# Window-attention softmax: max subtraction and row sums moved from the Vector engine into per-head Scalar-engine Exp activations, with matching changes to buffers and semaphores

A Trainium2 kernel in raw Bass, reviewed for correctness before it was run.

## The reference

~~~python
import numpy as np
import jax
import jax.numpy as jnp
def _softmax(x, axis=-1):
    return jax.nn.softmax(x, axis=axis)
def _gelu(x):
    return jax.nn.gelu(x, approximate=True)
def _silu(x):
    return jax.nn.silu(x)
def _sigmoid(x):
    return jax.nn.sigmoid(x)
def _layernorm(x, axis=-1, eps=1e-05):
    m = jnp.mean(x, axis=axis, keepdims=True)
    v = jnp.var(x, axis=axis, keepdims=True)
    return (x - m) / jnp.sqrt(v + eps)
def _scatter_add(tgt, idx, src, axis=0):
    return tgt.at[idx].add(src)
def _segment_sum(src, seg, n):
    return jax.ops.segment_sum(src, seg, n)
kernel_name = 'mk_macaron_d1_jaxref_r8_7cb82f'
def setup_inputs(seed: int=0):
    np.random.seed(seed)
    _w = jnp.asarray
    def _L0_attn_setup():
        import jax, jax.numpy as jnp
        import numpy as np
        DIM = 128
        HEADS = 16
        HIDDEN = 512
        EPS_ATTN = 1e-06
        EPS_LN = 1e-05
        def layer_norm(x, g, b):
            mu = jnp.mean(x, axis=-1, keepdims=True)
            var = jnp.var(x, axis=-1, keepdims=True)
            return (x - mu) * jax.lax.rsqrt(var + EPS_LN) * g + b
        key = jax.random.key(seed)
        ks = jax.random.split(key, 8)
        s = 0.02
        return {'x': jax.random.normal(ks[0], (4, 512, DIM), jnp.float32), 'norm1_g': jnp.ones((DIM,), jnp.float32), 'norm1_b': jnp.zeros((DIM,), jnp.float32), 'qkv_w': jax.random.normal(ks[1], (3 * DIM, DIM), jnp.float32) * s, 'proj_w': jax.random.normal(ks[2], (DIM, DIM), jnp.float32) * s, 'proj_b': jnp.zeros((DIM,), jnp.float32), 'norm2_g': jnp.ones((DIM,), jnp.float32), 'norm2_b': jnp.zeros((DIM,), jnp.float32), 'fc1_w': jax.random.normal(ks[3], (HIDDEN, DIM), jnp.float32) * s, 'fc1_b': jnp.zeros((HIDDEN,), jnp.float32), 'fc2_w': jax.random.normal(ks[4], (DIM, HIDDEN), jnp.float32) * s, 'fc2_b': jnp.zeros((DIM,), jnp.float32)}
    _L0_attn_in = _L0_attn_setup()
    def _L0_ffn_setup():
        import jax, jax.numpy as jnp
        import numpy as np
        DIM = 128
        DEPTH = 6
        HEADS = 16
        DIM_HEAD = 64
        WINDOW = 32
        INNER = HEADS * DIM_HEAD
        DIM_INNER = int(DIM * 4 * 2 / 3)
        QK_SCALE = 8.0
        def shift_tokens(t):
            a, s = jnp.split(t, 2, -1)
            s = jnp.pad(s, ((0, 0), (1, 0), (0, 0)))[:, :-1]
            return jnp.concatenate([a, s], -1)
        def l2norm(t):
            return t / jnp.maximum(jnp.linalg.norm(t, axis=-1, keepdims=True), 1e-12)
        def rotate_half(x):
            x1, x2 = jnp.split(x, 2, -1)
            return jnp.concatenate([-x2, x1], -1)
        def rotary_tables(n):
            half = jnp.arange(0, DIM_HEAD, 2, dtype=jnp.float32)
            inv_freq = 1.0 / 10000.0 ** (half / DIM_HEAD)
            t = jnp.arange(n, dtype=jnp.float32)
            freqs = t[:, None] * inv_freq[None, :]
            freqs = jnp.concatenate([freqs, freqs], -1)
            base_scale = (half + 0.4 * DIM_HEAD) / (1.4 * DIM_HEAD)
            power = (t - n // 2) / (WINDOW // 2)
            scale = base_scale[None, :] ** power[:, None]
            scale = jnp.concatenate([scale, scale], -1)
            return (freqs, scale)
        def local_attention(q, k, v):
            b, h, n, d = q.shape
            w = WINDOW
            nw = n // w
            bq = q.reshape(b, h, nw, w, d)
            bk = k.reshape(b, h, nw, w, d)
            bv = v.reshape(b, h, nw, w, d)
            def look(t):
                p = jnp.pad(t, ((0, 0), (0, 0), (1, 0), (0, 0), (0, 0)))
                return jnp.concatenate([p[:, :, :nw], p[:, :, 1:]], axis=3)
            bk2, bv2 = (look(bk), look(bv))
            seq = jnp.arange(n).reshape(nw, w)
            seq_p = jnp.pad(seq, ((1, 0), (0, 0)), constant_values=-1)
            jt = jnp.concatenate([seq_p[:nw], seq_p[1:]], axis=1)
            it = seq[:, :, None]
            jb = jt[:, None, :]
            mask = (it < jb) | (it > jb + w) | (jb == -1)
            sim = jnp.einsum('bhwie,bhwje->bhwij', bq, bk2) * QK_SCALE
            sim = jnp.where(mask, -jnp.finfo(sim.dtype).max, sim)
            attn = jax.nn.softmax(sim, -1)
            out = jnp.einsum('bhwij,bhwje->bhwie', attn, bv2)
            return out.reshape(b, h, n, d)
        def attn_layer(x, Wqkv, qs, ksc, Wo):
            b, n, _ = x.shape
            qkv = x @ Wqkv
            q, k, v = jnp.split(qkv, 3, -1)
            sh = lambda t: t.reshape(b, n, HEADS, DIM_HEAD).transpose(0, 2, 1, 3)
            q, k, v = (sh(q), sh(k), sh(v))
            q = l2norm(q) * qs
            k = l2norm(k) * ksc
            freqs, scale = rotary_tables(n)
            cos, sin = (jnp.cos(freqs), jnp.sin(freqs))
            q = q * cos * scale + rotate_half(q) * sin * scale
            inv = 1.0 / scale
            k = k * cos * inv + rotate_half(k) * sin * inv
            out = local_attention(q, k, v)
            out = out.transpose(0, 2, 1, 3).reshape(b, n, INNER)
            return out @ Wo
        def ffn_layer(x, g, bln, W1, b1, W2, b2):
            mu = x.mean(-1, keepdims=True)
            var = ((x - mu) ** 2).mean(-1, keepdims=True)
            xn = (x - mu) / jnp.sqrt(var + 1e-05) * g + bln
            hg = xn @ W1 + b1
            a, gate = jnp.split(hg, 2, -1)
            return a * jax.nn.gelu(gate, approximate=False) @ W2 + b2
        key = jax.random.key(seed)
        ks = jax.random.split(key, 8)
        B, N = (2, 256)
        init = lambda k, shape: jax.random.normal(k, shape, jnp.float32) * 0.02
        return {'x': jax.random.normal(ks[0], (B, N, DIM), jnp.float32), 'Wqkv': init(ks[1], (DEPTH, DIM, 3 * INNER)), 'q_scale': jnp.ones((DEPTH, DIM_HEAD), jnp.float32), 'k_scale': jnp.ones((DEPTH, DIM_HEAD), jnp.float32), 'Wo': init(ks[2], (DEPTH, INNER, DIM)), 'ln_g': jnp.ones((DEPTH, DIM), jnp.float32), 'ln_b': jnp.zeros((DEPTH, DIM), jnp.float32), 'W1': init(ks[3], (DEPTH, DIM, 2 * DIM_INNER)), 'b1': jnp.zeros((DEPTH, 2 * DIM_INNER), jnp.float32), 'W2': init(ks[4], (DEPTH, DIM_INNER, DIM)), 'b2': jnp.zeros((DEPTH, DIM), jnp.float32)}
    _L0_ffn_in = _L0_ffn_setup()
    _d = {'L0_attn_x': _L0_attn_in['x'], 'L0_attn_norm1_g': _L0_attn_in['norm1_g'], 'L0_attn_norm1_b': _L0_attn_in['norm1_b'], 'L0_attn_qkv_w': _L0_attn_in['qkv_w'], 'L0_attn_proj_w': _L0_attn_in['proj_w'], 'L0_attn_proj_b': _L0_attn_in['proj_b'], 'L0_attn_norm2_g': _L0_attn_in['norm2_g'], 'L0_attn_norm2_b': _L0_attn_in['norm2_b'], 'L0_attn_fc1_w': _L0_attn_in['fc1_w'], 'L0_attn_fc1_b': _L0_attn_in['fc1_b'], 'L0_attn_fc2_w': _L0_attn_in['fc2_w'], 'L0_attn_fc2_b': _L0_attn_in['fc2_b'], 'L0_ffn_Wqkv': _L0_ffn_in['Wqkv'], 'L0_ffn_q_scale': _L0_ffn_in['q_scale'], 'L0_ffn_k_scale': _L0_ffn_in['k_scale'], 'L0_ffn_Wo': _L0_ffn_in['Wo'], 'L0_ffn_ln_g': _L0_ffn_in['ln_g'], 'L0_ffn_ln_b': _L0_ffn_in['ln_b'], 'L0_ffn_W1': _L0_ffn_in['W1'], 'L0_ffn_b1': _L0_ffn_in['b1'], 'L0_ffn_W2': _L0_ffn_in['W2'], 'L0_ffn_b2': _L0_ffn_in['b2']}
    _x0 = _d['L0_attn_x']
    _d['L0_attn_x'] = jax.random.normal(jax.random.fold_in(jax.random.key(seed), 1), (1, 2048, 128), dtype=_x0.dtype)
    del _x0
    return _d
def reference(L0_attn_x, L0_attn_norm1_g, L0_attn_norm1_b, L0_attn_qkv_w, L0_attn_proj_w, L0_attn_proj_b, L0_attn_norm2_g, L0_attn_norm2_b, L0_attn_fc1_w, L0_attn_fc1_b, L0_attn_fc2_w, L0_attn_fc2_b, L0_ffn_Wqkv, L0_ffn_q_scale, L0_ffn_k_scale, L0_ffn_Wo, L0_ffn_ln_g, L0_ffn_ln_b, L0_ffn_W1, L0_ffn_b1, L0_ffn_W2, L0_ffn_b2):
    def _L0_attn_ref(x, norm1_g, norm1_b, qkv_w, proj_w, proj_b, norm2_g, norm2_b, fc1_w, fc1_b, fc2_w, fc2_b):
        import jax, jax.numpy as jnp
        import numpy as np
        DIM = 128
        HEADS = 16
        HIDDEN = 512
        EPS_ATTN = 1e-06
        EPS_LN = 1e-05
        def layer_norm(x, g, b):
            mu = jnp.mean(x, axis=-1, keepdims=True)
            var = jnp.var(x, axis=-1, keepdims=True)
            return (x - mu) * jax.lax.rsqrt(var + EPS_LN) * g + b
        B, N, C = x.shape
        H = HEADS
        d = C // H
        h = layer_norm(x, norm1_g, norm1_b)
        qkv = jnp.einsum('bnc,oc->bno', h, qkv_w)
        qkv = qkv.reshape(B, N, 3, H, d)
        q = jnp.transpose(qkv[:, :, 0], (0, 2, 1, 3))
        k = jnp.transpose(qkv[:, :, 1], (0, 2, 1, 3))
        v = jnp.transpose(qkv[:, :, 2], (0, 2, 1, 3))
        q = jax.nn.elu(q) + 1.0
        k = jax.nn.elu(k) + 1.0
        kv = jnp.einsum('bhnd,bhne->bhde', k, v)
        ksum = jnp.sum(k, axis=2)
        z = 1.0 / (jnp.einsum('bhnd,bhd->bhn', q, ksum) + EPS_ATTN)
        attn_out = jnp.einsum('bhnd,bhde->bhne', q, kv) * z[..., None]
        attn_out = jnp.transpose(attn_out, (0, 2, 1, 3)).reshape(B, N, C)
        attn_out = jnp.einsum('bnc,oc->bno', attn_out, proj_w) + proj_b
        x = x + attn_out
        h = layer_norm(x, norm2_g, norm2_b)
        h = jax.nn.gelu(jnp.einsum('bnc,hc->bnh', h, fc1_w) + fc1_b, approximate=False)
        h = jnp.einsum('bnh,ch->bnc', h, fc2_w) + fc2_b
        return x + h
    def _L0_ffn_ref(x, Wqkv, q_scale, k_scale, Wo, ln_g, ln_b, W1, b1, W2, b2):
        import jax, jax.numpy as jnp
        import numpy as np
        DIM = 128
        DEPTH = 6
        HEADS = 16
        DIM_HEAD = 64
        WINDOW = 32
        INNER = HEADS * DIM_HEAD
        DIM_INNER = int(DIM * 4 * 2 / 3)
        QK_SCALE = 8.0
        def shift_tokens(t):
            a, s = jnp.split(t, 2, -1)
            s = jnp.pad(s, ((0, 0), (1, 0), (0, 0)))[:, :-1]
            return jnp.concatenate([a, s], -1)
        def l2norm(t):
            return t / jnp.maximum(jnp.linalg.norm(t, axis=-1, keepdims=True), 1e-12)
        def rotate_half(x):
            x1, x2 = jnp.split(x, 2, -1)
            return jnp.concatenate([-x2, x1], -1)
        def rotary_tables(n):
            half = jnp.arange(0, DIM_HEAD, 2, dtype=jnp.float32)
            inv_freq = 1.0 / 10000.0 ** (half / DIM_HEAD)
            t = jnp.arange(n, dtype=jnp.float32)
            freqs = t[:, None] * inv_freq[None, :]
            freqs = jnp.concatenate([freqs, freqs], -1)
            base_scale = (half + 0.4 * DIM_HEAD) / (1.4 * DIM_HEAD)
            power = (t - n // 2) / (WINDOW // 2)
            scale = base_scale[None, :] ** power[:, None]
            scale = jnp.concatenate([scale, scale], -1)
            return (freqs, scale)
        def local_attention(q, k, v):
            b, h, n, d = q.shape
            w = WINDOW
            nw = n // w
            bq = q.reshape(b, h, nw, w, d)
            bk = k.reshape(b, h, nw, w, d)
            bv = v.reshape(b, h, nw, w, d)
            def look(t):
                p = jnp.pad(t, ((0, 0), (0, 0), (1, 0), (0, 0), (0, 0)))
                return jnp.concatenate([p[:, :, :nw], p[:, :, 1:]], axis=3)
            bk2, bv2 = (look(bk), look(bv))
            seq = jnp.arange(n).reshape(nw, w)
            seq_p = jnp.pad(seq, ((1, 0), (0, 0)), constant_values=-1)
            jt = jnp.concatenate([seq_p[:nw], seq_p[1:]], axis=1)
            it = seq[:, :, None]
            jb = jt[:, None, :]
            mask = (it < jb) | (it > jb + w) | (jb == -1)
            sim = jnp.einsum('bhwie,bhwje->bhwij', bq, bk2) * QK_SCALE
            sim = jnp.where(mask, -jnp.finfo(sim.dtype).max, sim)
            attn = jax.nn.softmax(sim, -1)
            out = jnp.einsum('bhwij,bhwje->bhwie', attn, bv2)
            return out.reshape(b, h, n, d)
        def attn_layer(x, Wqkv, qs, ksc, Wo):
            b, n, _ = x.shape
            qkv = x @ Wqkv
            q, k, v = jnp.split(qkv, 3, -1)
            sh = lambda t: t.reshape(b, n, HEADS, DIM_HEAD).transpose(0, 2, 1, 3)
            q, k, v = (sh(q), sh(k), sh(v))
            q = l2norm(q) * qs
            k = l2norm(k) * ksc
            freqs, scale = rotary_tables(n)
            cos, sin = (jnp.cos(freqs), jnp.sin(freqs))
            q = q * cos * scale + rotate_half(q) * sin * scale
            inv = 1.0 / scale
            k = k * cos * inv + rotate_half(k) * sin * inv
            out = local_attention(q, k, v)
            out = out.transpose(0, 2, 1, 3).reshape(b, n, INNER)
            return out @ Wo
        def ffn_layer(x, g, bln, W1, b1, W2, b2):
            mu = x.mean(-1, keepdims=True)
            var = ((x - mu) ** 2).mean(-1, keepdims=True)
            xn = (x - mu) / jnp.sqrt(var + 1e-05) * g + bln
            hg = xn @ W1 + b1
            a, gate = jnp.split(hg, 2, -1)
            return a * jax.nn.gelu(gate, approximate=False) @ W2 + b2
        for i in range(DEPTH):
            x = attn_layer(shift_tokens(x), Wqkv[i], q_scale[i], k_scale[i], Wo[i]) + x
            x = ffn_layer(shift_tokens(x), ln_g[i], ln_b[i], W1[i], b1[i], W2[i], b2[i]) + x
        return x
    x = L0_attn_x
    x = x + 0.5 * _L0_ffn_ref(_layernorm(x, axis=-1), L0_ffn_Wqkv, L0_ffn_q_scale, L0_ffn_k_scale, L0_ffn_Wo, L0_ffn_ln_g, L0_ffn_ln_b, L0_ffn_W1, L0_ffn_b1, L0_ffn_W2, L0_ffn_b2)
    x = x + _L0_attn_ref(_layernorm(x, axis=-1), L0_attn_norm1_g, L0_attn_norm1_b, L0_attn_qkv_w, L0_attn_proj_w, L0_attn_proj_b, L0_attn_norm2_g, L0_attn_norm2_b, L0_attn_fc1_w, L0_attn_fc1_b, L0_attn_fc2_w, L0_attn_fc2_b)
    x = x + 0.5 * _L0_ffn_ref(_layernorm(x, axis=-1), L0_ffn_Wqkv, L0_ffn_q_scale, L0_ffn_k_scale, L0_ffn_Wo, L0_ffn_ln_g, L0_ffn_ln_b, L0_ffn_W1, L0_ffn_b1, L0_ffn_W2, L0_ffn_b2)
    return x
_drawn_inputs = setup_inputs
def setup_inputs(seed=0):
    import zlib
    import numpy as np
    out = dict(_drawn_inputs(seed))
    spreads = {'L0_attn_norm1_g': (1.0, 0.6),
     'L0_attn_norm1_b': (0.0, 0.8),
     'L0_attn_proj_b': (0.0, 0.463),
     'L0_attn_norm2_g': (1.0, 0.6),
     'L0_attn_norm2_b': (0.0, 2.0),
     'L0_attn_fc1_b': (0.0, 0.8),
     'L0_attn_fc2_b': (0.0, 0.488),
     'L0_ffn_q_scale': (1.0, 0.6),
     'L0_ffn_k_scale': (1.0, 0.6),
     'L0_ffn_ln_g': (1.0, 0.6),
     'L0_ffn_ln_b': (0.0, 0.8),
     'L0_ffn_b1': (0.0, 0.8),
     'L0_ffn_b2': (0.0, 0.1)}
    factors = {'L0_attn_qkv_w': 8.0,
     'L0_attn_proj_w': 8.0,
     'L0_ffn_W1': 3.649,
     'L0_ffn_W2': 3.584,
     'L0_attn_fc1_w': 2.785}
    for name, (base, spread) in spreads.items():
        noise = np.random.default_rng([zlib.crc32(name.encode()), seed]).standard_normal(out[name].shape)
        drawn = base * np.exp(spread * noise) if base else spread * noise
        out[name] = jnp.asarray(drawn.astype(out[name].dtype))
    for name, factor in factors.items():
        out[name] = (out[name] * factor).astype(out[name].dtype)
    return out
~~~

## The kernel before

This version passed the check below.

Parts that the change does not touch are left out, as marked.

~~~python
from contextlib import ExitStack
import numpy as np
import concourse.bass as bass
from concourse import mybir
F32 = mybir.dt.float32
F32R = mybir.dt.float32r
BF16 = mybir.dt.bfloat16
I32 = mybir.dt.int32
ALU = mybir.AluOpType
ACT = mybir.ActivationFunctionType
AX = mybir.AxisListType
P = 128
NTOK = 2048
CH = 16
GT = 512
NG = NTOK // GT
DEPTH = 6
HEADS = 16
DH = 64
NP_ = HEADS // 2
WIN = 32
NW = P // WIN
DI = 341
FT = [(0, 114), (114, 114), (228, 113)]
MH = 8
EPS = 1e-5
QK_SCALE = 8.0
MASKED = -1.0e30
RSQRT_MAGIC = float(0x5F3759DF)
RSQRT_UNIT = 1.5
RAW, TQ, TK, SB, OB = 0, 2, 3, 4, 6
CEN, VAR, RB, YB = 0, 1, 1, 7
HB = (4, 5, 2, 3)
S_G, S_B, S_B2, S_B1A, S_B1G, NSMALL = 0, 1, 2, 3, 6, 9
M_G1, M_B1, M_PB, M_G2, M_B2, M_FC2B, M_FC1B, NMSMALL = 0, 1, 2, 3, 4, 5, 6, 10
def shape_constants():
# ... lines 37 to 44 left out
    rot = np.concatenate(
        [RSQRT_UNIT * np.concatenate([cos, cos, -sin, sin], 1) * np.tile(s, 4) for s in (scale, 1.0 / scale)], 1)
    rot = rot.astype(np.float32).reshape(CH, P, 4 * DH).transpose(1, 0, 2)
    to_next = np.tile(base ** (P / (WIN // 2)), 4).astype(np.float32).reshape(P, 1)
# ... lines 49 to 62 left out
def build(nc, a, out):
    ctx = ExitStack()
    with ctx:
        def sb(name, shape, dt=F32):
            return ctx.enter_context(nc.sbuf_tensor(name, shape, dt))
        def sem(name):
            return ctx.enter_context(nc.semaphore(name))
        XR = sb("XR", [P, NTOK])
        XA = sb("XA", [P, NTOK + 1])
        XB = sb("XB", [P, NTOK + 1])
        ROT = sb("ROT", [P, CH, 4 * DH])
        NEXT = sb("NEXT", [P, 1])
        MASKF = sb("MASKF", [P, 2, 2 * WIN])
        MASK = sb("MASK", [P, 2, 2 * WIN], BF16)
        EYE = sb("EYE", [P, P])
        EYEB = sb("EYEB", [P, P], BF16)
        CENTER = sb("CENTER", [P, P])
        BLOCKS = sb("BLOCKS", [P, P])
        SPREAD = sb("SPREAD", [P, P])
        MEAN = sb("MEAN", [P, 1])
        WH = sb("WH", [P, 3 * HEADS * DH], F32R)
        WL = sb("WL", [P, 3 * HEADS * DH], F32R)
        WO = sb("WO", [P, NP_, P])
        QKS = sb("QKS", [P, 4 * DH])
        W1 = sb("W1", [P, 2 * DI])
        W2 = sb("W2", [P, 3, P])
        SMALL = sb("SMALL", [P, NSMALL])
        XH = sb("XH", [P, 2, P], F32R)
        XL = sb("XL", [P, 2, P], F32R)
        RAWQK = sb("RAWQK", [P, 2, HEADS, DH])
        SQ = sb("SQ", [P, 2, HEADS, DH])
        SS = sb("SS", [P, 2 * HEADS])
        NX = sb("NX", [P, 2 * HEADS])
        NU = sb("NU", [P, 2 * HEADS])
        RN = sb("RN", [P, 2, HEADS])
        TAB = sb("TAB", [P, 4 * DH])
        QN = sb("QN", [P, 2, HEADS, DH])
        U = sb("U", [P, 2, HEADS, DH])
        V = sb("V", [P, 2, HEADS, DH])
        QT = sb("QT", [P, 2, NP_, P])
        KT = sb("KT", [P, 2, NP_, WIN + P])
        MX = sb("MX", [P, HEADS])
        SM = sb("SM", [P, HEADS, 2 * WIN])
        SUM = sb("SUM", [P, HEADS])
        PR = sb("PR", [P, HEADS, 2 * WIN])
        PT = sb("PT", [P, NP_, P])
        VS = sb("VS", [P, 2, HEADS * DH])
        V2 = sb("V2", [P, 2, NW, NP_ * DH])
        ON = sb("ON", [P, HEADS, DH])
        OT = sb("OT", [P, NP_, P])
        XF = sb("XF", [P, GT])
        D2 = RAWQK[:, 0, 0:8, :].rearrange("p a b -> p (a b)")
        DG = RAWQK[:, 0, 8:16, :].rearrange("p a b -> p (a b)")
        DIAG = RAWQK[:, 1, 0:8, :].rearrange("p a b -> p (a b)")
        V4 = sb("V4", [P, 4])
        NX4 = sb("NX4", [P, 4])
        NU4 = sb("NU4", [P, 4])
        R4 = sb("R4", [P, 4])
        XN = sb("XN", [P, NG, GT])
        gb_ = QT[:, :, :, :].rearrange("p a b c -> p (a b c)")
        ht_ = KT[:, :, :, :].rearrange("p a b c -> p (a b c)")
        GB = gb_[:, 0:3 * GT].rearrange("p (i t) -> p i t", t=GT)
        HT = ht_[:, 0:4 * GT].rearrange("p (i t) -> p i t", t=GT)
        W_IN = [U[:, 0], U[:, 1], V[:, 0]]
        W_IN = [w.rearrange("p a b -> p (a b)") for w in W_IN]
        DG4 = U[:, :, :, :].rearrange("p a b c -> p (a b c)").rearrange("p (g t) -> p g t", t=GT)
        v_flat = V[:, :, :, :].rearrange("p a b c -> p (a b c)")
        D2M = v_flat[:, 0:2 * GT].rearrange("p (g t) -> p g t", t=GT)
        DIAGM = v_flat[:, 2 * GT:4 * GT].rearrange("p (g t) -> p g t", t=GT)
        HTM = (HT, DG4)
        XIO = QN[:, :, :, :].rearrange("p a b c -> p (a b c)").rearrange("p (c d) -> p c d", d=P)
        WQM = sb("WQM", [P, P])
        WKVM = sb("WKVM", [P, 2 * P])
        PROJ = sb("PROJ", [P, P])
        FC1 = sb("FC1", [P, 4 * P])
        FC2 = sb("FC2", [P, 4, P])
        MSMALL = sb("MSMALL", [P, NMSMALL])
        QB = QT[:, :, :, :].rearrange("p a b c -> p (a b c)")
        EL = SQ[:, :, :, :].rearrange("p a b c -> p (a b c)").rearrange("p (g t) -> p g t", t=GT)
        K4 = SM[:, :, :].rearrange("p a b -> p (a b)")[:, 0:GT].rearrange("p (j d) -> p j d", d=P)
        VX = sb("VX", [P, 4, P + 1])
        KVM = PR[:, 0:2, :].rearrange("p a b -> p (a b)")
        KSM = PR[:, 2:4, :].rearrange("p a b -> p (a b)")
        KS1 = sb("KS1", [P, 1])
        PS = ctx.enter_context(nc.psum_tensor("PS", [P, 8, 512], F32))
        consts = sem("consts"); init = sem("init"); cast = sem("cast")
        attn_w = sem("attn_w"); ffn_w = sem("ffn_w"); mid_w = sem("mid_w")
        w_in = sem("w_in"); w_high = sem("w_high"); w_split = sem("w_split"); xs_high = sem("xs_high"); xs_ready = sem("xs_ready"); tab_ready = sem("tab_ready")
        raw_q = sem("raw_q"); raw_k = sem("raw_k"); raw_v = sem("raw_v")
        sq_q = sem("sq_q"); sq_k = sem("sq_k"); v_evac = sem("v_evac")
        cp_q = sem("cp_q"); cp_k = sem("cp_k"); ptev0 = sem("ptev0"); raw_v0 = sem("raw_v0"); v0_evac = sem("v0_evac")
        qn_ready = sem("qn_ready"); u_q = sem("u_q"); u_k = sem("u_k"); rot_q = sem("rot_q"); vv_ready = sem("vv_ready"); rot_ready = sem("rot_ready")
        t0_ready = sem("t0_ready"); t1_ready = sem("t1_ready")
        tevq = sem("tevq"); tevq1 = sem("tevq1"); tev0 = sem("tev0"); tev1 = sem("tev1"); halo_ready = sem("halo_ready")
        s_ready = sem("s_ready"); sm_ready = sem("sm_ready"); e_ready = sem("e_ready")
        rs_ready = sem("rs_ready"); on_ready = sem("on_ready"); to_ready = sem("to_ready")
        pt_ready = sem("pt_ready"); ptev = sem("ptev")
        v2_even = sem("v2_even"); v2_odd = sem("v2_odd")
        o_ready = sem("o_ready"); otev = sem("otev"); wo_ready = sem("wo_ready"); xb_ready = sem("xb_ready")
        xa_ready = sem("xa_ready")
        xf_ready = sem("xf_ready"); cen_ready = sem("cen_ready"); d2_ready = sem("d2_ready")
        dg_ready = sem("dg_ready"); var_ready = sem("var_ready"); r4_ready = sem("r4_ready")
        diag_ready = sem("diag_ready"); rb_ready = sem("rb_ready"); ln_done = sem("ln_done")
        h_ready = sem("h_ready"); gelu_ready = sem("gelu_ready"); ht_ready = sem("ht_ready"); y_ready = sem("y_ready")
        m_cen = sem("m_cen"); m_d2 = sem("m_d2"); m_dg = sem("m_dg"); m_var = sem("m_var"); m_r = sem("m_r")
        m_diag = sem("m_diag"); m_rb = sem("m_rb"); m_ln = sem("m_ln")
        x_in = sem("x_in"); xt_ready = sem("xt_ready"); xr_ready = sem("xr_ready")
        mq_ready = sem("mq_ready"); mkv_ready = sem("mkv_ready"); el_q = sem("el_q"); el_k = sem("el_k")
        ex_q = sem("ex_q"); ex_k = sem("ex_k"); mq_done = sem("mq_done"); k4_ready = sem("k4_ready")
        vx_ready = sem("vx_ready"); kv_ready = sem("kv_ready"); kvm_ready = sem("kvm_ready")
        num_ready = sem("num_ready"); ao_ready = sem("ao_ready"); proj_ready = sem("proj_ready")
        x1_ready = sem("x1_ready"); mh_ready = sem("mh_ready"); mg_ready = sem("mg_ready")
        my_ready = sem("my_ready"); xr_mid = sem("xr_mid"); xr_half = sem("xr_half")
        o_t = sem("o_t"); o_c = sem("o_c"); stored = sem("stored")
        def val(eng, x):
            return x if isinstance(x, int) else eng.snap(x)
# ... lines 179 to 181 left out
        V2_INC = 16 * V2_DMAS
        def split(ap):
            return ap.rearrange("p (r j) d -> p r j d", r=2)
        def paired(ap):
            return ap.rearrange("p (j r) d -> p r j d", r=2)
        def per_dim(ap, n):
            return ap.unsqueeze(1).unsqueeze(1).broadcast_to([P, 2, NP_, n])
        def rep(ap, shape, axis):
            return ap.unsqueeze(axis).broadcast_to(shape)
        def stages(i):
# ... lines 192 to 248 left out
        def _(pe):
# ... lines 250 to 334 left out
            def step(p, i, c, v2, within=None, part=None):
# ... lines 336 to 371 left out
                if cc:
                    score(p, range(6, 8)).then_inc(s_ready, 1)
                if d:
                    pe.wait_ge(otev, c(-2))
                    for h in range(NP_):
                        mm = pe.matmul(PS[:, OB, 0:P], WO[:, h, :], OT[:, h, :], start=(h == 0), stop=(h == NP_ - 1))
                    mm.then_inc(wo_ready, 1)
                if within and cc:
                    within()
                if b:
                    pe.wait_ge(rot_q, c(0))
                    turn_qk(0, [0])
                    pe.wait_ge(rot_ready, c(0))
                    turn_qk(0, [1]).then_inc(t0_ready, 1)
                if a:
                    pe.wait_ge(cp_k, c(1))
                    project(2, p, 0).then_inc(raw_v0, 1)
                if b:
                    pe.wait_ge(halo_ready, c(0))
                    if past(i, 2):
                        pe.wait_ge(sm_ready, c(-1))
                    for r in range(2):
                        pe.matmul(PS[:, SB + r, :], EYEB[:, :],
                                  rep(MASK[:, 1 if isinstance(i, int) and i == 1 else 0, :], [P, NP_, 2 * WIN], 1),
                                  start=True, stop=False, skip_group_check=True)
                    pe.wait_ge(tevq, c(0))
                    turn_qk(1, [0])
                    pe.wait_ge(tev0, c(0))
                    turn_qk(1, [1]).then_inc(t1_ready, 1)
                    score(q, range(0, 2))
                if cc:
                    pe.wait_ge(e_ready, c(-1))
                    pe.wait_ge(v2_odd if p else v2_even, v2(-2))
                    if b:
                        pe.wait_ge(tevq1, c(0))
                    turn(lambda j: PR[:, 2 * j:2 * j + 2, :].rearrange("p r k -> p (r k)"), both[:4])
                    if b:
                        pe.wait_ge(tev1, c(0))
                    turn(lambda j: PR[:, 2 * j:2 * j + 2, :].rearrange("p r k -> p (r k)"), both[4:]).then_inc(pt_ready, 1)
                if b:
                    score(q, range(2, 4))
# ... lines 413 to 422 left out
            def norm_before(inv, lay, g):
                L = val(pe, lay * 4 + lncount(inv))
                if g == 0:
                    pe.wait_ge(v_evac, val(pe, lay * CH + (inv * DEPTH + 1) * CH))
                else:
                    ln_spread(val(pe, L + (g - 1)))
                if g < 3:
                    pe.wait_ge(ptev, val(pe, lay * CH + (inv * DEPTH * CH + CH + g - 2)))
                ln_center(val(pe, L + g), XF[:, :], xf_ready, val(pe, lay * 4 + (inv * DEPTH * 4 + g + 1)))
            def hidden(inv, lay, g, tiles):
                G3 = lay * 12 + inv * DEPTH * 12
                for t in tiles:
                    gate, n = t < 3, t % 3
                    if g == 0 and t < 4:
                        if t == 2:
                            pe.wait_ge(xb_ready, val(pe, lay * CH + (inv * DEPTH + 1) * CH))
                    elif t in (1, 2):
                        pe.wait_ge(ht_ready, val(pe, G3 + (3 * g - 3 + t)))
                    elif t == 0:
                        pe.wait_ge(gelu_ready, val(pe, G3 + 3 * g))
                    elif t == 3:
                        pe.wait_ge(ht_ready, val(pe, G3 + 3 * g))
                    else:
                        pe.wait_ge(gelu_ready, val(pe, G3 + (3 * g + t - 3)))
                    at, rows = FT[n]
                    at += DI if gate else 0
                    pe.matmul(PS[0:rows, HB[(6 * g + t) % 4], :], W1[:, at:at + rows], XN[:, g, :],
                              start=True, stop=True).then_inc(h_ready, 1)
            def norm_within(inv, lay, g):
                ln_var(val(pe, lay * 4 + (lncount(inv) + g)))
                if g == 2:
                    pe.wait_ge(ffn_w, val(pe, lay * (16 * F_DMAS) + (inv * DEPTH + 1) * 16 * F_DMAS))
                    pe.wait_ge(sm_ready, val(pe, lay * CH + (inv * DEPTH + 1) * CH))
                    pe.wait_ge(ln_done, val(pe, lay * 4 + (lncount(inv) + 1)))
                    hidden(inv, lay, 0, range(0, 2))
            def ffn(inv, lay, start_next):
                L = val(pe, lay * 4 + (lncount(inv) + 0))
                G = val(pe, lay * 4 + inv * DEPTH * 4)
                G3 = val(pe, lay * 12 + inv * DEPTH * 12)
                hidden(inv, lay, 0, range(2, 3))
                norm_before(inv, lay, NG - 1)
                hidden(inv, lay, 0, range(3, 6))
                ln_var(val(pe, L + (NG - 1)))
                for g in range(NG):
                    if g + 1 < NG:
                        pe.wait_ge(ln_done, val(pe, L + (g + 2)))
                        hidden(inv, lay, g + 1, range(0, 3))
                    if g > 0:
                        if g == 1:
                            pe.wait_ge(ln_done, val(pe, L + NG))
                        start_next(g - 1)
# ... lines 474 to 553 left out
        def _(act):
            def ln(v, scale):
                act.wait_ge(cen_ready, val(act, v + 1))
                act.activation(D2, PS[:, CEN, :], ACT.Square).then_inc(d2_ready, 1)
                act.wait_ge(ln_done, v)
                act.activation(DG, PS[:, CEN, :], ACT.Copy, scale=scale).then_inc(dg_ready, 1)
            act.wait_ge(consts, 16 * 6)
            act.activation(MASK[:, :, :], MASKF[:, :, :], ACT.Copy)
            act.activation(EYEB[:, :], EYE[:, :], ACT.Copy).then_inc(cast, 1)
            for b in range(4):
                act.wait_ge(xt_ready, b + 1)
                act.activation(XR[:, b * GT:(b + 1) * GT], PS[:, b, :], ACT.Copy).then_inc(xr_ready, 1)
            def attn_start(inv, lay):
                act.wait_ge(init, 5)
                act.wait_ge(xa_ready, val(act, lay * 4 + (inv * DEPTH * 4 + 1 + 4 * inv)))
                act.wait_ge(ln_done, val(act, lay * 4 + lncount(inv)))
            def step(p, i, c, v2, within=None, part=None):
# ... lines 571 to 581 left out
                def evac(g, ready, done, done_q=None):
                    act.wait_ge(ready, c(0))
                    ins = act.activation(QT[:, q, 4 * g:4 * g + 4, :], PS[:, TQ, :].rearrange("p (j t) -> p j t", t=P), ACT.Copy)
                    if done_q is not None:
                        ins.then_inc(done_q, 1)
                    act.activation(KT[:, q, 4 * g:4 * g + 4, WIN:], PS[:, TK, :].rearrange("p (j t) -> p j t", t=P),
                                   ACT.Copy).then_inc(done, 1)
# ... lines 589 to 599 left out
                        shift(P, 1)
                    else:
                        keep_values(0)
                        keep_values(1)
                    return
                if a:
                    if past(i, 1):
                        act.wait_ge(qn_ready, c(0))
                    raw(0, raw_q, cp_q, sq_q)
                if d:
                    act.wait_ge(to_ready, c(-2))
                    act.activation(OT[:, :, :].rearrange("p (b j) t -> p b (j t)", b=2), PS[:, TQ:TQ + 2, :],
                                   ACT.Copy).then_inc(otev, 1)
                if a:
                    raw(1, raw_k, cp_k, sq_k)
                if b:
                    evac(0, t0_ready, tev0, tevq)
                if cc:
                    act.wait_ge(sm_ready, c(-1))
                    if past(i, 3):
                        act.wait_ge(pt_ready, c(-2))
                        act.wait_ge(rs_ready, c(-2))
                    act.activation(paired(PR[:, :, :]), split(SM[:, :, :]), ACT.Exp,
                                   scale=QK_SCALE).then_inc(e_ready, 1)
                if b:
                    evac(1, t1_ready, tev1, tevq1)
                    if past(i, 2):
                        act.wait_ge(s_ready, c(-1))
                    act.wait_ge(tev1, c(0))
                    act.activation(KT[:, p, :, 0:WIN], KT[:, q, :, P:P + WIN], ACT.Copy,
                                   scale=NEXT[:, :]).then_inc(halo_ready, 1)
                if cc:
                    act.wait_ge(pt_ready, c(-1))
                    act.activation(PT[:, 0:4, :].rearrange("p j t -> p (j t)"), PS[:, TQ, :], ACT.Copy).then_inc(ptev0, 1)
                    act.activation(PT[:, 4:8, :].rearrange("p j t -> p (j t)"), PS[:, TK, :], ACT.Copy).then_inc(ptev, 1)
                if a and not (isinstance(i, int) and i == CH - 1):
                    if past(i, 1):
                        act.wait_ge(raw_v, c(0))
                    shift(i * P + P, q)
                if a:
                    if past(i, 2):
                        act.wait_ge(v2_odd if p else v2_even, v2(-2))
# ... lines 642 to 645 left out
            def norm_before(inv, lay, g):
                L = val(act, lay * 4 + lncount(inv))
                if g == 0:
                    act.wait_ge(ffn_w, val(act, lay * (16 * F_DMAS) + (inv * DEPTH + 1) * 16 * F_DMAS))
                    act.wait_ge(qn_ready, val(act, lay * CH + (inv * DEPTH + 1) * CH))
                else:
                    act.wait_ge(cen_ready, val(act, L + g))
                act.wait_ge(xb_ready, val(act, lay * CH + (inv * DEPTH * CH + 4 * g + 4)))
                at = g * GT
                act.activation(XF[0:DH, :], XB[0:DH, at + 1:at + 1 + GT], ACT.Copy)
                act.activation(XF[DH:P, :], XB[DH:P, at:at + GT], ACT.Copy).then_inc(xf_ready, 1)
                ln(val(act, L + g), SMALL[:, S_G:S_G + 1])
            def norm_within(inv, lay, g):
                pass
            def ffn(inv, lay, start_next):
# ... lines 661 to 663 left out
                for g in range(NG):
                    if g == 2:
                        start_next(0)
                    for n, (_, rows) in enumerate(FT):
# ... lines 668 to 670 left out
                        act.activation(GB[0:rows, n, :], PS[0:rows, HB[(6 * g + n) % 4], :], ACT.Gelu,
                                       bias=SMALL[0:rows, S_B1G + n:S_B1G + n + 1]).then_inc(gelu_ready, 1)
                    if g > 1:
                        start_next(g - 1)
                start_next(3)
            stack = layers(act, step, attn_start, ffn, norm_before, norm_within, parts=4)
            def norm_all(b, scale):
                for g in range(NG):
                    n = 4 * b + g
# ... lines 680 to 683 left out
                    if b > 0:
                        act.wait_ge(m_ln, n - 3)
                    act.activation(DG4[:, g, :], PS[:, 2 * (n % 2), :], ACT.Copy, scale=scale).then_inc(m_dg, 1)
            act.wait_ge(w_split, 3)
            norm_all(0, 1.0)
# ... lines 689 to 693 left out
            for g in range(NG):
                a = 2 * (g % 2)
                act.wait_ge(el_q, g + 1)
                act.activation(EL[:, a, :], EL[:, a, :], ACT.Exp).then_inc(ex_q, 1)
                act.wait_ge(mkv_ready, g + 1)
                if g > 0:
# ... lines 700 to 702 left out
                act.wait_ge(el_k, g + 1)
                act.activation(EL[:, a + 1, :], EL[:, a + 1, :], ACT.Exp).then_inc(ex_k, 1)
            norm_all(3, MSMALL[:, M_G2:M_G2 + 1])
            for g in range(NG):
                for n in range(4):
# ... lines 708 to 710 left out
                    act.activation(HTM[g % 2][:, n, :], PS[:, 3 + n, :], ACT.Gelu,
                                   bias=MSMALL[:, M_FC1B + n:M_FC1B + n + 1]).then_inc(mg_ready, 1)
            norm_all(4, 1.0)
            stack(1)
# ... lines 715 to 719 left out
        def _(dve):
# ... lines 721 to 725 left out
            dve.memset(VS[:, 1, :], 0.0).then_inc(o_ready, 2)
            dve.memset(KT[:, 0, :, 0:WIN], 0.0).then_inc(halo_ready, 1)
            for first in (cen_ready, d2_ready, dg_ready, var_ready, r4_ready, diag_ready, rb_ready, ln_done):
                dve.engine_nop().then_inc(first, 1)
# ... lines 730 to 753 left out
            def ln_rstd(v):
                dve.wait_ge(var_ready, value(v, 1))
                dve.tensor_copy(V4[:, :], PS[:, VAR, 0:4])
                dve.drain()
                rsqrt(R4[:, :], V4[:, :], NX4[:, :], NU4[:, :], EPS, ALU.add).then_inc(r4_ready, 1)
                dve.drain()
            def ln_diag(v):
                dve.wait_ge(rb_ready, v)
                for j in range(4):
                    ins = dve.tensor_scalar(DIAG[:, j * P:(j + 1) * P], EYE[:, :], R4[:, j:j + 1], None, ALU.mult)
                ins.then_inc(diag_ready, 1)
            def ln_apply(v, o, bias):
                dve.wait_ge(rb_ready, value(v, 1))
                dve.wait_ge(dg_ready, value(v, 1))
                dve.tensor_tensor(o, DG, PS[:, RB, :], ALU.mult)
                dve.drain()
                dve.tensor_scalar(o, o, bias, None, ALU.add).then_inc(ln_done, 1)
            def attn_start(inv, lay):
                pass
            def normalise(i, c):
# ... lines 774 to 778 left out
                for k in range(2):
                    ins = dve.tensor_tensor(QN[:, k], RAWQK[:, k], rep(RN[:, k, :], [P, HEADS, DH], 2), ALU.mult)
                ins.then_inc(qn_ready, 1)
            def rotate(k, n):
                if k == 0:
                    dve.wait_ge(tab_ready, n)
                dve.tensor_tensor(paired(U[:, k]), split(QN[:, k]), per_dim(TAB[:, 2 * k * DH:(2 * k + 1) * DH], DH),
                                  ALU.mult).then_inc((u_q, u_k)[k], 1)
            def step(p, i, c, v2, within=None, part=None):
                a, b, cc, d = stages(i)
                def rest(k, at, buf):
# ... lines 790 to 792 left out
                    dve.tensor_tensor(XL[DH:P, buf, :], XA[DH:P, bass.ds(at, P)], XH[DH:P, buf, :].bitcast(F32),
                                      ALU.subtract).then_inc(xs_ready, 1)
                def sum_squares(k):
                    dve.wait_ge((sq_q, sq_k)[k], c(1))
                    dve.tensor_reduce(SS[:, k * HEADS:(k + 1) * HEADS], SQ[:, k], AX.X, ALU.add)
                if part is not None:
                    if part == 0:
# ... lines 800 to 808 left out
                        rotate(0, c(1))
                    return
                if d:
                    dve.wait_ge(o_ready, c(0))
                    rsum = SUM[:, :].rearrange("p (j r) -> p r j", r=2).unsqueeze(3).broadcast_to([P, 2, NP_, DH])
                    dve.tensor_tensor(split(ON[:, :, :]), PS[:, OB:OB + 2, :].rearrange("p r (j d) -> p r j d", d=DH),
                                      rsum, ALU.mult).then_inc(on_ready, 1)
                if b:
                    rotate(1, None)
                if within and not cc:
                    within()
                if a:
                    sum_squares(0)
                if cc:
                    dve.wait_ge(s_ready, c(-1))
                    sc = PS[:, SB:SB + 2, :].rearrange("p b (j k) -> p (b j) k", k=2 * WIN)
                    dve.tensor_reduce(MX[:, :], sc, AX.X, ALU.max)
                    dve.drain()
                    dve.tensor_tensor(SM[:, :, :], sc, rep(MX[:, :], [P, HEADS, 2 * WIN], 2),
                                      ALU.subtract).then_inc(sm_ready, 1)
                if a:
                    sum_squares(1)
                if d:
                    dve.wait_ge(wo_ready, c(-2))
                    at = (i - 3) * P + 1
                    dve.tensor_tensor(XB[:, bass.ds(at, P)], PS[:, OB, 0:P], XA[:, bass.ds(at, P)],
                                      ALU.add).then_inc(xb_ready, 1)
                if within and cc:
                    within()
                if a:
                    normalise(i, c)
                if a and not (isinstance(i, int) and i == CH - 1):
                    rest(2, i * P + P, 1 - p)
                if cc:
                    dve.wait_ge(e_ready, c(-1))
                    dve.tensor_reduce(SUM[:, :], PR[:, :, :], AX.X, ALU.add)
                if a or cc:
                    dve.drain()
                if cc:
                    dve.reciprocal(SUM[:, :], SUM[:, :]).then_inc(rs_ready, 1)
                if a:
                    if past(i, 1):
                        dve.wait_ge(rot_ready, c(0))
                    rotate(0, c(1))
                if cc:
                    dve.drain()
            def norm_before(inv, lay, g):
                if g == 0:
                    dve.wait_ge(ffn_w, val(dve, lay * (16 * F_DMAS) + (inv * DEPTH + 1) * 16 * F_DMAS))
                else:
                    ln_apply(val(dve, lay * 4 + (lncount(inv) + g - 1)), XN[:, g - 1, :], SMALL[:, S_B:S_B + 1])
            def norm_within(inv, lay, g):
                v = val(dve, lay * 4 + (lncount(inv) + g))
                ln_rstd(v)
                ln_diag(v)
            def ffn(inv, lay, start_next):
                G = val(dve, lay * 4 + inv * DEPTH * 4)
# ... lines 866 to 868 left out
                for g in range(NG):
                    for n, (_, rows) in enumerate(FT):
# ... lines 871 to 874 left out
                        dve.scalar_tensor_tensor(HT[0:rows, n, :], PS[0:rows, HB[(6 * g + n + 3) % 4], :],
                                                 SMALL[0:rows, S_B1A + n:S_B1A + n + 1], GB[0:rows, n, :],
                                                 ALU.add, ALU.mult).then_inc(ht_ready, 1)
                    if g == 0:
                        norm_within(inv, lay, NG - 1)
# ... lines 880 to 883 left out
                    dve.scalar_tensor_tensor(XA[:, s], PS[:, YB, :], SMALL[:, S_B2:S_B2 + 1], XB[:, s],
                                             ALU.add, ALU.add).then_inc(xa_ready, 1)
                    if g == 0:
                        norm_before(inv, lay, NG)
                start_next(3)
            stack = layers(dve, step, attn_start, ffn, norm_before, norm_within, parts=4)
            def norm_all(b, o, bias=None, done=None):
                dve.wait_ge(m_var, 4 * b + 4)
                dve.tensor_copy(SS[:, 0:16], PS[:, VAR, 0:16])
                dve.drain()
                r = RN[:, 0, :]
                rsqrt(r, SS[:, 0:16], NX[:, 0:16], NU[:, 0:16], EPS, ALU.add).then_inc(m_r, 1)
                dve.drain()
                def apply(g):
# ... lines 898 to 901 left out
                    if bias is not None:
                        dve.drain()
                        ins = dve.tensor_scalar(o(g), o(g), bias, None, ALU.add)
                    ins.then_inc(m_ln, 1)
                    if done is not None:
                        dve.engine_nop().then_inc(done, 1)
                for g in range(NG):
# ... lines 909 to 911 left out
                    for j in range(4):
                        ins = dve.tensor_scalar(DIAGM[:, n % 2, j * P:(j + 1) * P], EYE[:, :],
                                                r[:, 4 * g + j:4 * g + j + 1], None, ALU.mult)
                    ins.then_inc(m_diag, 1)
                    if g > 0:
                        apply(g - 1)
# ... lines 918 to 920 left out
            def add_half():
                for g in range(NG):
                    r = XR[:, g * GT:(g + 1) * GT]
                    dve.scalar_tensor_tensor(r, XA[:, 1 + g * GT:1 + (g + 1) * GT], 0.5, r,
                                             ALU.mult, ALU.add).then_inc(xr_half, 1)
            dve.wait_ge(consts, 16 * 6)
            norm_all(0, lambda g: group(XA, g, 1), done=xa_ready)
# ... lines 928 to 934 left out
            for g in range(NG):
# ... lines 936 to 942 left out
                dve.wait_ge(ex_q, g + 1)
                dve.scalar_tensor_tensor(group(QB, g), PS[:, a, :], 0.0, eq, ALU.max, ALU.add).then_inc(mq_done, 1)
                dve.wait_ge(ex_k, g + 1)
                if g > 0:
                    dve.wait_ge(kv_ready, g)
                dve.scalar_tensor_tensor(K4, keys, 0.0, ek, ALU.max, ALU.add).then_inc(k4_ready, 1)
            dve.drain()
            dve.wait_ge(kv_ready, NG)
            dve.tensor_copy(KS1[:, :], PS[:, 7, P:P + 1])
            dve.tensor_tensor(KVM, PS[:, 7, 0:P], BLOCKS[:, :], ALU.mult)
            dve.drain()
            dve.tensor_scalar(KSM, BLOCKS[:, :], KS1[:, :], None, ALU.mult).then_inc(kvm_ready, 1)
            def add_projected(g):
                dve.wait_ge(proj_ready, g + 1)
                dve.scalar_tensor_tensor(group(XB, g, 1), PS[:, 2 * (g % 2), :], MSMALL[:, M_PB:M_PB + 1],
                                         group(XB, g, 1), ALU.add, ALU.add).then_inc(x1_ready, 1)
            for g in range(NG):
                den = XF[:, :]
# ... lines 961 to 964 left out
                dve.drain()
                dve.tensor_tensor(EL[:, g % 2, :], PS[:, 3 + 2 * (g % 2), :], den, ALU.mult).then_inc(ao_ready, 1)
                dve.drain()
                if g > 0:
# ... lines 969 to 971 left out
            for g in range(NG):
# ... lines 973 to 975 left out
                dve.drain()
                dve.tensor_tensor(group(XR, g), group(XR, g), x, ALU.add).then_inc(xr_mid, 1)
            norm_all(4, lambda g: group(XA, g, 1), done=xa_ready)
            stack(1)
# ... lines 980 to 982 left out
        def _(pool):
            pool.wait_ge(consts, 16 * 6)
            def split_weights(number, base):
                pool.wait_ge(w_in, number)
                for k in range(3):
                    w = slice(k * HEADS * DH, (k + 1) * HEADS * DH)
                    pool.tensor_tensor(WH[:, w], W_IN[k], XB[:, 0:1].broadcast_to([P, HEADS * DH]),
                                       ALU.add).then_inc(w_high, 1)
                    pool.wait_ge(w_high, base(k + 1))
                    pool.tensor_tensor(WL[:, w], W_IN[k], WH[:, w].bitcast(F32), ALU.subtract).then_inc(w_split, 1)
            pool.wait_ge(init, 5)
            split_weights(16 * W_DMAS, lambda k: k)
            def attn_start(inv, lay):
                pool.wait_ge(attn_w, pool.snap(lay * (16 * A_DMAS) + (inv * DEPTH + 1) * 16 * A_DMAS))
            def step(p, i, c, v2, within=None, part=None):
# ... lines 998 to 1001 left out
                rot = ROT[:, bass.ds(i, 1), :].rearrange("p a b -> p (a b)")
                pool.tensor_tensor(TAB[:, :], rot, QKS[:, :], ALU.mult).then_inc(tab_ready, 1)
                pool.wait_ge(tab_ready, c(1))
                pool.wait_ge(qn_ready, c(1))
# ... lines 1006 to 1008 left out
                for k in range(2):
                    for h in range(2):
                        t = TAB[:, (2 * k + 1) * DH + h * half:(2 * k + 1) * DH + (h + 1) * half]
                        ins = pool.tensor_tensor(paired(V[:, k])[:, :, :, h * half:(h + 1) * half],
                                                 split(QN[:, k])[:, :, :, (1 - h) * half:(2 - h) * half],
                                                 per_dim(t, half), ALU.mult)
                ins.then_inc(vv_ready, 1)
                pool.wait_ge(u_q, c(1))
                pool.wait_ge(vv_ready, c(1))
                pool.tensor_tensor(V[:, 0], V[:, 0], U[:, 0], ALU.add).then_inc(rot_q, 1)
                pool.wait_ge(u_k, c(1))
                pool.tensor_tensor(V[:, 1], V[:, 1], U[:, 1], ALU.add).then_inc(rot_ready, 1)
            def ffn(inv, lay, start_next):
                split_weights(pool.snap(lay * (16 * W_DMAS) + (inv * DEPTH + 2) * 16 * W_DMAS),
# ... lines 1023 to 1027 left out
        def _(sp):
# ... lines 1029 to 1060 left out
            def step(p, i, c, v2, within=None, part=None):
# ... lines 1062 to 1066 left out
                for r in range(2):
                    cols = slice(r * 512, (r + 1) * 512)
                    for w in range(NW):
                        own = VS[WIN * w:WIN * (w + 1), p, cols]
                        before = VS[WIN * (w - 1):WIN * w, p, cols] if w else VS[P - WIN:P, 1 - p, cols]
                        sp.dma_start(V2[DH * r:DH * r + WIN, p, w, :], before).then_inc(done, 16)
                        sp.dma_start(V2[DH * r + WIN:DH * (r + 1), p, w, :], own).then_inc(done, 16)
            def ffn(inv, lay, start_next):
                sp.wait_ge(init, 5)
                sp.wait_ge(t1_ready, sp.snap(lay * CH + (inv * DEPTH + 1) * CH))
                load_projections(lay + 1)
                sp.wait_ge(init, 5)
                sp.wait_ge(xb_ready, sp.snap(lay * CH + (inv * DEPTH + 1) * CH))
                load_attn(lay + 1)
            sp.wait_ge(init, 5)
# ... lines 1082 to 1092 left out
def kernel(**inputs):
# ... lines 1094 to 1124 left out
    aps = {n: nc.dram_tensor(n, v.shape, mybir.dt.from_np(v.dtype), kind="ExternalInput").ap() for n, v in arrays.items()}
    out = nc.dram_tensor("out", (1, NTOK, P), F32, kind="ExternalOutput").ap()
# ... lines 1127 to 1130 left out
~~~

## The change

The change drops the [128, 16, 64] subtraction on the Vector engine and the later row-sum reduction. The Vector engine now produces only the negated, scaled row maximum `NB`. The Scalar engine then reads the scores straight from PSUM in sixteen Exp activations, with `NB` as the bias and `accum_out` giving each head's row sum. `SM` disappears, `K4` gets its own buffer `K4S`, and the PE waits that protect the score banks move from `sm_ready` to `e_ready`.

~~~diff
--- before.py
+++ after.py
@@ -101,9 +101,10 @@
         V = sb("V", [P, 2, HEADS, DH])
         QT = sb("QT", [P, 2, NP_, P])
         KT = sb("KT", [P, 2, NP_, WIN + P])
         MX = sb("MX", [P, HEADS])
-        SM = sb("SM", [P, HEADS, 2 * WIN])
+        NB = sb("NB", [P, HEADS])
+        K4S = sb("K4S", [P, GT])
         SUM = sb("SUM", [P, HEADS])
         PR = sb("PR", [P, HEADS, 2 * WIN])
         PT = sb("PT", [P, NP_, P])
         VS = sb("VS", [P, 2, HEADS * DH])
@@ -138,9 +139,9 @@
         FC2 = sb("FC2", [P, 4, P])
         MSMALL = sb("MSMALL", [P, NMSMALL])
         QB = QT[:, :, :, :].rearrange("p a b c -> p (a b c)")
         EL = SQ[:, :, :, :].rearrange("p a b c -> p (a b c)").rearrange("p (g t) -> p g t", t=GT)
-        K4 = SM[:, :, :].rearrange("p a b -> p (a b)")[:, 0:GT].rearrange("p (j d) -> p j d", d=P)
+        K4 = K4S[:, :].rearrange("p (j d) -> p j d", d=P)
         VX = sb("VX", [P, 4, P + 1])
         KVM = PR[:, 0:2, :].rearrange("p a b -> p (a b)")
         KSM = PR[:, 2:4, :].rearrange("p a b -> p (a b)")
         KS1 = sb("KS1", [P, 1])
@@ -153,9 +154,9 @@
         cp_q = sem("cp_q"); cp_k = sem("cp_k"); ptev0 = sem("ptev0"); raw_v0 = sem("raw_v0"); v0_evac = sem("v0_evac")
         qn_ready = sem("qn_ready"); u_q = sem("u_q"); u_k = sem("u_k"); rot_q = sem("rot_q"); vv_ready = sem("vv_ready"); rot_ready = sem("rot_ready")
         t0_ready = sem("t0_ready"); t1_ready = sem("t1_ready")
         tevq = sem("tevq"); tevq1 = sem("tevq1"); tev0 = sem("tev0"); tev1 = sem("tev1"); halo_ready = sem("halo_ready")
-        s_ready = sem("s_ready"); sm_ready = sem("sm_ready"); e_ready = sem("e_ready")
+        s_ready = sem("s_ready"); nb_ready = sem("nb_ready"); e_ready = sem("e_ready")
         rs_ready = sem("rs_ready"); on_ready = sem("on_ready"); to_ready = sem("to_ready")
         pt_ready = sem("pt_ready"); ptev = sem("ptev")
         v2_even = sem("v2_even"); v2_odd = sem("v2_odd")
         o_ready = sem("o_ready"); otev = sem("otev"); wo_ready = sem("wo_ready"); xb_ready = sem("xb_ready")
@@ -388,9 +389,9 @@
                     project(2, p, 0).then_inc(raw_v0, 1)
                 if b:
                     pe.wait_ge(halo_ready, c(0))
                     if past(i, 2):
-                        pe.wait_ge(sm_ready, c(-1))
+                        pe.wait_ge(e_ready, c(-1))
                     for r in range(2):
                         pe.matmul(PS[:, SB + r, :], EYEB[:, :],
                                   rep(MASK[:, 1 if isinstance(i, int) and i == 1 else 0, :], [P, NP_, 2 * WIN], 1),
                                   start=True, stop=False, skip_group_check=True)
@@ -451,9 +452,9 @@
             def norm_within(inv, lay, g):
                 ln_var(val(pe, lay * 4 + (lncount(inv) + g)))
                 if g == 2:
                     pe.wait_ge(ffn_w, val(pe, lay * (16 * F_DMAS) + (inv * DEPTH + 1) * 16 * F_DMAS))
-                    pe.wait_ge(sm_ready, val(pe, lay * CH + (inv * DEPTH + 1) * CH))
+                    pe.wait_ge(e_ready, val(pe, lay * CH + (inv * DEPTH + 1) * CH))
                     pe.wait_ge(ln_done, val(pe, lay * 4 + (lncount(inv) + 1)))
                     hidden(inv, lay, 0, range(0, 2))
             def ffn(inv, lay, start_next):
                 L = val(pe, lay * 4 + (lncount(inv) + 0))
@@ -614,14 +615,18 @@
                     raw(1, raw_k, cp_k, sq_k)
                 if b:
                     evac(0, t0_ready, tev0, tevq)
                 if cc:
-                    act.wait_ge(sm_ready, c(-1))
+                    act.wait_ge(nb_ready, c(-1))
                     if past(i, 3):
                         act.wait_ge(pt_ready, c(-2))
                         act.wait_ge(rs_ready, c(-2))
-                    act.activation(paired(PR[:, :, :]), split(SM[:, :, :]), ACT.Exp,
-                                   scale=QK_SCALE).then_inc(e_ready, 1)
+                    for h in range(HEADS):
+                        r, j = h % 2, h // 2
+                        ins = act.activation(PR[:, h, :], PS[:, SB + r, j * 2 * WIN:(j + 1) * 2 * WIN], ACT.Exp,
+                                             bias=NB[:, r * NP_ + j:r * NP_ + j + 1], scale=QK_SCALE,
+                                             accum_out=SUM[:, h:h + 1])
+                    ins.then_inc(e_ready, 1)
                 if b:
                     evac(1, t1_ready, tev1, tevq1)
                     if past(i, 2):
                         act.wait_ge(s_ready, c(-1))
@@ -823,10 +828,9 @@
                     dve.wait_ge(s_ready, c(-1))
                     sc = PS[:, SB:SB + 2, :].rearrange("p b (j k) -> p (b j) k", k=2 * WIN)
                     dve.tensor_reduce(MX[:, :], sc, AX.X, ALU.max)
                     dve.drain()
-                    dve.tensor_tensor(SM[:, :, :], sc, rep(MX[:, :], [P, HEADS, 2 * WIN], 2),
-                                      ALU.subtract).then_inc(sm_ready, 1)
+                    dve.tensor_scalar(NB[:, :], MX[:, :], -QK_SCALE, None, ALU.mult).then_inc(nb_ready, 1)
                 if a:
                     sum_squares(1)
                 if d:
                     dve.wait_ge(wo_ready, c(-2))
@@ -840,9 +844,8 @@
                 if a and not (isinstance(i, int) and i == CH - 1):
                     rest(2, i * P + P, 1 - p)
                 if cc:
                     dve.wait_ge(e_ready, c(-1))
-                    dve.tensor_reduce(SUM[:, :], PR[:, :, :], AX.X, ALU.add)
                 if a or cc:
                     dve.drain()
                 if cc:
                     dve.reciprocal(SUM[:, :], SUM[:, :]).then_inc(rs_ready, 1)
~~~

## The check

The check is the build for the chip, then a run in the instruction-level simulator with its race detector on. The run must end, and the outputs must be finite and agree with the reference within bounds. The ways it can end:

A. it passes
B. a data race: two accesses to the same memory (SBUF, PSUM or DRAM) that nothing orders, a PSUM bank conflict among them
C. a semaphore race: a wait that different increments can meet, or an increment or clear that is not ordered with a wait and can change what the wait sees
D. deadlock or hang: instructions wait on each other for ever, whether the build finds the cycle, the simulator stops, or the run times out
E. NaN or inf turns up in an output or on the way
F. wrong values: finite, but they differ from the reference by more than the check allows
G. a read of memory that was never written or still holds another tile's data, or an access out of bounds
H. the build refuses the kernel: no space, an operand or instruction that the hardware rules do not allow, or a check of the builder such as low-precision accumulation
I. the chip stops the program with an error

## The review, before the run

**Score banks 4 and 5 (`SB`, `SB+1`).** PE writes them; DVE reads them for `MX`; ACT now reads them for the exponent.
- `s_ready` orders PE before DVE. `nb_ready` sits on an instruction behind the reduce and a `dve.drain()`, so the DVE read has ended before ACT starts. The two readers cannot collide on a bank.
- The next writer is the mask matmul. It now waits `pe.wait_ge(e_ready, c(-1))`, which is raised by the last of the sixteen activations. ACT completes in order, and the kernel already relies on this: the two `XF` copies share one `xf_ready`.
- The other writer is `hidden(inv, lay, 0, range(0, 2))`, where `HB[0]`, `HB[1]` are 4 and 5. Its wait also moved to `e_ready`, at the full layer count.

**Counts.** `nb_ready` and `e_ready` each rise once per `cc` step, 16 per layer, because only the final `ins` carries the increment. Step i waits for `c(-1)`, the value `sm_ready` used. Each semaphore has one producer engine.

**New edge PE → ACT, checked for a cycle.**
- In step i, ACT's Exp needs its own `raw` and `evac(0)`, PE's `to_ready` at `c(-2)` for the `OT` copy ahead of it, DVE's `nb_ready`, and `pt_ready`/`rs_ready` at `c(-2)`, the last two belonging to the previous step.
- `evac(0)` needs `t0_ready`, and DVE needs `s_ready`. PE issues both before it blocks on `e_ready`. The `cp_k` wait in between is met by `raw(1)`, ahead of the Exp.
- In the tail, the `ptev` targets in `norm_before` (CH-2, CH-1, CH) put `norm_within` for g = 2 in step 18. The sixteenth `e_ready` comes in step 17 and needs nothing from that call. No cycle.

**`SUM`, now written by ACT.** This place deserves the least trust, since the buffer gained a second writer.
- ACT write to DVE reciprocal: `dve.wait_ge(e_ready, c(-1))` is kept although the reduction under it has gone.
- DVE's last read of the old value is the `ON` multiply at the head of the next step. It precedes the drain and `nb_ready`, so ACT cannot overwrite `SUM` early.
- At step 2 of a new layer the `rs_ready` wait is skipped, but `nb_ready` of that step still follows step 18's `ON` in DVE order.
- `accum_out` must overwrite rather than add to old bytes, as a sum of that activation's results. If it added, uninitialised or reciprocal values would enter. The Trainium skill's page on ScalarE activation tables describes the results being summed in the engine's accumulator, which supports a plain write-out.

**`NB` and `PR`.** DVE rewrites `NB` only after waiting for the previous step's `e_ready`. `PR` is still guarded by `pt_ready`; at a layer start ACT has already waited for the last transposes before copying `PT`.

**Head order.** The old path mapped `SM[r*8+j]` to `PR[2j+r]`. The new one uses `r, j = h % 2, h // 2`, bank `SB + r`, columns `j*64` to `j*64+63`, bias column `r*8+j`, and `SUM[:, h]`. For h = 5, that is r = 1, j = 2, bank 5, columns 128–191, bias column 10. `MX` is in (bank, j) order, so column 10 is right. `rsum` still reads `SUM` as `(j r)`.

**Numerics.** Multiplying by 8 is exact in fp32, so 8x − 8max is at most zero and equals the old argument up to rounding. Masked entries reach about −8e30, finite, and Exp gives 0. The row maximum contributes 1, so the reciprocal is safe.

**Shapes and space.** The bias and `accum_out` operands are fp32 [128, 1] in SBUF. The input is a 64-column PSUM run inside one bank. Removing `SM` frees 4 KiB per partition; `K4S` and `NB` add just over 2 KiB. `K4S` has exactly the 512 columns that `K4` needs.

**Remaining doubt.** An omitted line could still name `SM` or `sm_ready`, or the builder could treat the accumulator write apart from the activation's increment. Nothing visible suggests either.

A 88%, B 4%, C 1%, D 2%, E 1%, F 1%, G 1%, H 2%, I 0%.

Forecast: A

## The result

The version passed the check.

## An earlier try

An earlier version of this change failed with a data race:

~~~text
RaceCondition: Single-core race (core 0)
READ(QN) without proper synchronization with prior op WRITE(QN) which is DVE instruction #86, but this READ is only synchronized with DVE instructions through #85.
Prior Instruction I-10528 : DVE TensorTensor wait:S[vv_ready]>=R[DVE_tmp_10525] out=[dt.float32@QN_set:[[2048, 128], [1, 1024]]] in=[dt.float32@RAWQK_set:[[2048, 128], [1, 1024]], dt.float32@RN_set:[[32, 128], [1, 16], [0, 64]]] op=AluOpType.mult 
Current Instruction I-10537 : DVE TensorTensor wait:S[tab_ready]>=R[DVE_tmp_10497] out=[dt.float32@U_set:[[2048, 128], [64, 2], [128, 8], [1, 64]]] in=[dt.float32@QN_set:[[2048, 128], [1, 1024]], dt.float32@TAB_set:[[256, 128], [0, 2], [0, 8], [1, 64]]] op=AluOpType.mult  update:S[u_q]++1
~~~

From that version to this one:

~~~diff
--- before.py
+++ after.py
@@ -839,18 +839,20 @@
                                       ALU.add).then_inc(xb_ready, 1)
                 if within and cc:
                     within()
                 if a:
                     normalise(i, c)
                 if a and not (isinstance(i, int) and i == CH - 1):
                     rest(2, i * P + P, 1 - p)
                 if cc:
                     dve.wait_ge(e_ready, c(-1))
+                if a or cc:
+                    dve.drain()
                 if cc:
                     dve.reciprocal(SUM[:, :], SUM[:, :]).then_inc(rs_ready, 1)
                 if a:
                     if past(i, 1):
                         dve.wait_ge(rot_ready, c(0))
                     rotate(0, c(1))
                 if cc:
                     dve.drain()
             def norm_before(inv, lay, g):
~~~

## Why

**The drain after the `e_ready` wait.** The earlier try decides this place. It lacked `if a or cc:` / `dve.drain()` between `dve.wait_ge(e_ready, c(-1))` and the reciprocal, and the race detector stopped it on `QN`, a buffer the softmax does not use.

The writer is the multiply in `normalise`, `dve.tensor_tensor(QN[:, k], RAWQK[:, k], ...)`. The reader is `rotate(0, c(1))`, on the same engine.

No semaphore orders that pair. `rotate` waits for `tab_ready`, but Pool raises it on the `TAB` multiply, before its own `pool.wait_ge(qn_ready, c(1))`. `dve.wait_ge(rot_ready, c(0))` concerns the previous chunk. The drain is the only order between the two, and with it back the version passed.

In the old code the drain also separated the row-sum reduction from the reciprocal. With the reduction gone it can look spare, but its guard `a or cc` shows a second use. The printed message does not say which trip raced.

**Score banks.** ACT now reads banks `SB` and `SB + 1` after DVE. `nb_ready` is raised behind the `MX` reduction and a drain, so DVE has finished before ACT reads. The mask matmul waits `pe.wait_ge(e_ready, c(-1))`, and `hidden(..., range(0, 2))` waits for the full layer count. Had the mask matmul's wait been renamed to `nb_ready`, PE could overwrite scores that ACT is still reading (not run). For `hidden`, PE's own `e_ready` wait before the last transposes appears to give that order already.

**Waits against code order.** PE issues `score(p, range(6, 8)).then_inc(s_ready, 1)` and `turn_qk(0, [1]).then_inc(t0_ready, 1)` ahead of its new `e_ready` wait. DVE's `nb_ready` and ACT's `evac(0, ...)` therefore do not depend on anything behind that wait. The run ended, so no cycle exists.

**`SUM`.** ACT's write reaches the reciprocal through `e_ready`. The old value is last read by the `ON` multiply, which stands before the `MX` reduction, the drain and `nb_ready` in DVE order. The `rs_ready` wait alone would not protect it, because the reciprocal comes before that multiply. A second order appears to exist: ACT waits for `to_ready` at `c(-2)`, the transposes of that same `ON`, before its Exp, though PE's lines for them are left out.

**Counts.** Only the last of sixteen activations carries `e_ready`, so it still rises once per `cc` step. An increment on every head would raise it sixteen times per step and release the waits early (not run).

**Values.** Head h reads bank `SB + h % 2`, block `h // 2`, and bias column `r * NP_ + j`, the (bank, block) order of `MX`. Multiplying the maximum by -8 is exact, so the argument equals the old one up to rounding. The matching outputs show that, in the simulator, `accum_out` gives each head its own sum: a sum carried from head to head would have spoiled the division.

**Not settled.** No run removes the waits one by one, so apart from the drain, which of them are strictly needed rests on reading. Whether the change is faster is not shown.

## On a chip

The pass leaves open whether `e_ready`, attached to an activation that also writes `accum_out`, covers the landing of that small write on silicon; nothing shown settles it. By the Trainium skill's page "ScalarE: Activation LUTs", Exp on the chip is a table fit with measured errors up to 165 ULP, and no chip run is shown.

## The review in hindsight

The forecast was right. Three steps carried it: the score banks closed through `nb_ready` and `e_ready`, the column for h = 5 worked out, and the PE to ACT edge walked for a cycle. The omitted uses of `SM` and `sm_ready` that it left as a doubt are closed by the build and run.

There is one real gap. It named `SUM` as the least trusted place and remarked that the wait "is kept although the reduction under it has gone", but did not ask what the drain just below still orders. `QN` is not mentioned at all. That drain is where the earlier try failed: `normalise` writes `QN`, `rotate(0, c(1))` reads it, and `tab_ready` is raised before Pool has waited for `qn_ready`. The guard `if a or cc:` pointed to a use outside the softmax.

## What to carry to other kernels

When an instruction beside a drain is removed, list every access before the drain and every access after it on that engine, since one drain may serve several pairs. A semaphore wait in between helps only if its increment comes after the write in question. The Trainium skill's page "VectorE: DVE Perf Modes" says that program order alone does not make a same-engine read after write safe. When a second engine begins to read a PSUM bank, check that the next writer's wait covers every reader, and that the two readers are ordered with each other, since two engines on one bank and quadrant at once conflict.
